# A change to a kernel

A Trainium2 kernel in raw Bass. Each change is traced through the code before it is run; then its result is given, and at the end why.

## The inputs

From the reference program:

~~~python
kernel_name = 'mk_vit_tower_d2_tok_img768_r4_787efd'
~~~

The reference program's inputs, by name, type and shape:

~~~text
x: float32 [64, 64, 64, 3]
L0_tok_W: float32 [768, 192]
L0_tok_b: float32 [192]
L0_tok_pos_emb: float32 [16, 192]
L0_attn_W_qkv: float32 [192, 576]
L0_attn_b_qkv: float32 [576]
L0_ffn_phi: float32 [4, 256, 192]
L0_ffn_w1: float32 [4, 192, 768]
L0_ffn_b1: float32 [4, 768]
L0_ffn_w2: float32 [4, 768, 192]
L0_ffn_b2: float32 [4, 192]
L1_attn_qA: float32 [192, 48]
L1_attn_qB: float32 [48, 192]
L1_attn_kA: float32 [192, 48]
L1_attn_kB: float32 [48, 192]
L1_attn_vA: float32 [192, 48]
L1_attn_vB: float32 [48, 192]
L1_attn_o_w: float32 [192, 192]
L1_ffn_Wg: float32 [192, 4]
L1_ffn_bg: float32 [4]
L1_ffn_Wge: float32 [4, 192, 8]
L1_ffn_bge: float32 [4, 8]
L1_ffn_W1: float32 [32, 192, 768]
L1_ffn_b1: float32 [32, 768]
L1_ffn_W2: float32 [32, 768, 192]
L1_ffn_b2: float32 [32, 192]
~~~

## The kernel

This version passes the check below. Parts that the changes do not touch are left out, as marked.

~~~python
import numpy as np
import concourse.bass as bass
from concourse import mybir
from contextlib import ExitStack
F32 = mybir.dt.float32
BF16 = mybir.dt.bfloat16
U32 = mybir.dt.uint32
I32 = mybir.dt.int32
ACT = mybir.ActivationFunctionType
ALU = mybir.AluOpType
AX = mybir.AxisListType
P = 128
IMAGES, PATCHES, D = 64, 16, 192
TOKENS = IMAGES * PATCHES
TILES = TOKENS // P
TILE_IMAGES = P // PATCHES
KD, NKD = 96, 2
PATCH_CHUNKS = 768 // P
EPS = 1e-5
BIG = float(2.0 ** 100)
# ... lines 21 to 23 left out
HC = HID // P
# ... lines 25 to 34 left out
MOE_TILES = (TOPK * TOKENS + EXPERTS * (P - 1)) // P
LANE_BITS = 7
KQ = 64
ROW = D + KQ + TOPK
TOPK_SHIFT = TOKENS.bit_length() - 1
class Chain:
    def __init__(self, eng, sem, base=0, turn=None):
        self.eng, self.sem, self.base, self.n, self.turn = eng, sem, base, 0, turn
    def after(self, ins):
        self.n += 1
        ins.then_inc(self.sem, 1)
        self.eng.wait_ge(self.sem, self.base + self.n)
        if self.turn is not None:
            self.eng.sem_inc(self.turn, 1)
class Scope(ExitStack):
    ended = []
    def __init__(self, nc, stage):
        super().__init__()
        self.nc, self.stage = nc, stage
    def sb(self, name, shape, dt=F32):
        return self.enter_context(self.nc.sbuf_tensor(f"{self.stage}_{name}", shape, dt))
    def ps(self, name, shape, dt=F32):
        return self.enter_context(self.nc.psum_tensor(f"{self.stage}_{name}", shape, dt))
    def sem(self, name):
        sem = self.nc.alloc_semaphore(f"{self.stage}_{name}")
        Scope.ended.append(sem)
        return sem
# ... lines 62 to 71 left out
def embed(nc, g, xT, tokW, pos_rows, tok_b_rows, loads, loaded):
    with Scope(nc, "emb") as s:
# ... lines 74 to 78 left out
        w_in = [s.sem(f"w_in{j}") for j in range(PATCH_CHUNKS)]
        rows_in, bias_ready, acc_ready, h_done = (s.sem(n) for n in ("rows_in", "bias_ready", "acc_ready", "h_done"))
# ... lines 81 to 108 left out
        def _(dve):
# ... lines 110 to 112 left out
            for i in range(TILES):
                dve.wait_ge(acc_ready, i + 1)
                dve.tensor_tensor(g.h[:, i, :], acc[i][:, 0:D], pos[:], ALU.add).then_inc(h_done, 1)
            dve.wait_ge(h_done, TILES)
def layernorm(nc, g, stage, banks=None, loads=(), loaded=None):
    with Scope(nc, stage) as s:
# ... lines 119 to 122 left out
        stats_ready, mv_ready, step, var_ready, sd_ready, xn_ready, t_ready, xnT_done = (
            s.sem(n) for n in ("stats_ready", "mv_ready", "step", "var_ready", "sd_ready", "xn_ready", "t_ready", "xnT_done"))
        block = s.block()
        @block.sync
        def _(sp):
            for dst, src in loads:
                sp.dma_start(dst, src).then_inc(loaded, 16)
        @block.vector
        def _(dve):
# ... lines 132 to 138 left out
            dve.tensor_scalar(ve[:], mv[:, :, 1], EPS, None, ALU.add).then_inc(var_ready, 1)
# ... lines 140 to 146 left out
            for i in range(TILES):
                dve.tensor_scalar(g.xn[:, i, :], g.h[:, i, :], r[:, i:i + 1], nmr[:, i:i + 1],
                                  ALU.mult, ALU.add).then_inc(xn_ready, 1)
        @block.tensor
        def _(pe):
            pe.wait_ge(g.ident_in, 16)
            keep_busy(pe, g, psT[-1], 16)
            for i in range(TILES):
                pe.wait_ge(xn_ready, i + 1)
                for k in range(NKD):
                    at = (i % 2 * NKD + k) * P
                    tr = pe.transpose(psT[i // 2][0:KD, at:at + P], g.xn[:, i, k * KD:(k + 1) * KD], g.ident[:])
                tr.then_inc(t_ready, 1)
        @block.scalar
        def _(act):
            act.wait_ge(var_ready, 1)
            act.activation(sd[:], ve[:], ACT.Sqrt).then_inc(sd_ready, 1)
            for j in range(TILES // 2):
                act.wait_ge(t_ready, 2 * j + 2)
                for k in range(NKD):
# ... lines 167 to 249 stand in the diff
    GROUP = 32
    GROUPS = P // GROUP
    def __init__(self, s, g, a):
        KM, PER, HEADS = self.KM, self.PER, self.HEADS
        self.w = s.sb("w", [KD, NKD, 3 * D])
        self.bias, self.hm, self.kbias = s.sb("bias", [KD, 4]), s.sb("hm", [KD, PER]), s.sb("kbias", [KD, 2 * PER])
        self.bv = s.sb("bv", [P, D])
        self.qT = s.sb("qT", [KM, 2, TOKENS])
        self.v = s.sb("v", [P, TILES, HEADS, self.GROUP])
        self.oT = s.sb("oT", [P, 2, HEADS * self.GROUP])
        self.centered, self.turned = (s.sb(n, [P, 2, HEADS, self.GROUP]) for n in ("centered", "turned"))
        self.probT = s.sb("probT", [P, 2, HEADS, P])
        self.top, self.rinv = (s.sb(n, [P, 2, HEADS]) for n in ("top", "rinv"))
        self.o = s.sb("o", [P, 2, D])
        self.kTm = [g.Dn[0:KM, 0:PER, :], g.CT[0:KM, 0:PER, :]]
        self.w_in, self.mask_in = s.sem("w_in"), s.sem("mask_in")
        self.loads = [(self.w[:], a["wqkv"]), (self.bias[:], a["bqk"]), (self.kbias[:], a["bk_heads"]), (self.hm[:], a["head_mask0"]),
                      (self.bv[:], a["bv_rows"])]
        self.mask_loads = [(self.qT[KD:KM, b, :], a["parity_q"]) for b in range(2)]
        self.mask_loads += [(self.kTm[b][KD:KM], a["parity_k"]) for b in range(2)]
def attention0(nc, g, t):
    DH, HEADS, PER, KM, GROUP, GROUPS = t.DH, t.HEADS, t.PER, t.KM, t.GROUP, t.GROUPS
    PARTS = (2, 3, 0, 1)
    EACH = PER + 1
    with Scope(nc, "at0") as s:
        banks = [s.ps(f"b{i}", [P, 512]) for i in range(8)]
        sc, qk, vp, (oT, ov) = banks[0:2], {2: banks[2], 3: banks[3], 0: banks[4], 1: banks[2]}, banks[5], banks[6:8]
        (qk_ready, qk_act, qk_dve, v_ready, v_done, zeroed, sc_ready, top_done, sub_done, turned, exp_done, oT_ready, oT_done, ov_ready, rinv_done,
         o_done, h_done) = (
            s.sem(n) for n in ("qk_ready", "qk_act", "qk_dve", "v_ready", "v_done", "zeroed", "sc_ready", "top_done", "sub_done",
# ... lines 280 to 282 left out
        def group(i, j):
            return slice(i * P + j * GROUP, i * P + (j + 1) * GROUP)
        def part(n):
            half = n // 4
            return PARTS[n % 4], half, slice(half * 512, (half + 1) * 512)
        @block.tensor
        def _(pe):
            pe.wait_ge(t.w_in, 16 * len(t.loads))
            def queries_and_keys(n):
                which, half, cols = part(n)
                if half > 0 and which == 2:
                    pe.wait_ge(qk_dve, EACH * half)
                if half > 0 and which in (0, 3):
                    pe.wait_ge(qk_act, EACH * half)
                if which == 1:
                    pe.wait_ge(qk_dve, EACH * half + PER)
# ... lines 299 to 302 left out
            def values(i):
                if i >= 1:
                    pe.wait_ge(v_done, i)
                for k in range(NKD):
                    mm = pe.matmul(vp[:, 0:D], g.xnT[:, k, i * P:(i + 1) * P], t.w[:, k, 2 * D:3 * D],
                                   start=(k == 0), stop=(k == NKD - 1))
                mm.then_inc(v_ready, 1)
            def scores(i):
                if i % 4 == 0:
                    pe.wait_ge(qk_act, EACH * (i // 4 + 1))
                    pe.wait_ge(qk_dve, EACH * (i // 4 + 1))
                if i >= 2:
                    pe.wait_ge(sub_done, i - 1)
                for b in range(2):
                    for j in range(GROUPS):
                        mm = pe.matmul(sc[i % 2][j * GROUP:(j + 1) * GROUP, b * PER * GROUP:(b + 1) * PER * GROUP],
                                       t.qT[:, b, group(i, j)], t.kTm[b][:, :, group(i, j)], start=True, stop=True)
                mm.then_inc(sc_ready, 1)
            def outputs(i):
                pe.wait_ge(exp_done, GROUPS * (i + 1))
                pe.wait_ge(v_done, i + 1)
                if i >= 1:
                    pe.wait_ge(oT_done, i)
                for h in range(HEADS):
                    rows = slice(h % GROUPS * GROUP, (h % GROUPS + 1) * GROUP)
                    mm = pe.matmul(oT[rows, h // GROUPS * P:(h // GROUPS + 1) * P], t.v[:, i, h, :], t.probT[:, i % 2, h, :],
                                   start=True, stop=True)
                mm.then_inc(oT_ready, 1)
            def turn(i):
# ... lines 332 to 334 left out
                for k in range(HEADS // GROUPS):
                    tr = pe.transpose(ov[:, k * P:(k + 1) * P], t.oT[:, i % 2, k * P:(k + 1) * P], g.ident[:])
# ... lines 337 to 362 left out
        def _(act):
            act.wait_ge(t.w_in, 16 * len(t.loads))
            def leave(n):
                act.wait_ge(qk_ready, n + 1)
                which, half, cols = part(n)
                if which == 0:
                    act.activation(t.qT[0:KD, 0, cols], qk[0][0:KD, :], ACT.Identity, bias=t.bias[:, 0:1]).then_inc(qk_act, 1)
                else:
                    for hd in range(PER):
                        act.activation(t.kTm[1][0:KD, hd, cols], qk[3][0:KD, :], ACT.Identity,
                                       bias=t.kbias[:, PER + hd:PER + hd + 1], scale=t.hm[:, hd:hd + 1]).then_inc(qk_act, 1)
            def leave_outputs(i):
                act.wait_ge(oT_ready, i + 1)
                if i >= 2:
                    act.wait_ge(ov_ready, i - 1)
                act.activation(t.oT[:, i % 2, :], oT[:, 0:HEADS * GROUP], ACT.Copy).then_inc(oT_done, 1)
# ... lines 379 to 381 left out
            for i in range(TILES):
# ... lines 383 to 385 left out
                for j in range(GROUPS):
                    rows = slice(j * GROUP, (j + 1) * GROUP)
# ... lines 388 to 404 left out
        def _(dve):
            dve.wait_ge(t.w_in, 16 * len(t.loads))
            def leave(n):
                dve.wait_ge(qk_ready, n + 1)
                which, half, cols = part(n)
                if which == 1:
                    dve.tensor_scalar(t.qT[0:KD, 1, cols], qk[1][0:KD, :], t.bias[:, 1:2], None, ALU.add).then_inc(qk_dve, 1)
                for hd in range(PER if which == 2 else 0):
                    dve.tensor_scalar(t.kTm[0][0:KD, hd, cols], qk[2][0:KD, :], t.bias[:, 2:3], t.hm[:, hd:hd + 1],
                                      ALU.add, ALU.mult).then_inc(qk_dve, 1)
            def leave_values(i):
                dve.wait_ge(v_ready, i + 1)
                dve.tensor_tensor(t.v[:, i, :, 0:DH], vp[:, 0:D].rearrange("p (h d) -> p h d", h=HEADS),
                                  t.bv[:].rearrange("p (h d) -> p h d", h=HEADS), ALU.add).then_inc(v_done, 1)
            def center(i):
                view = sc[i % 2][:, 0:HEADS * GROUP].rearrange("p (h c) -> p h c", h=HEADS)
                dve.wait_ge(sc_ready, i + 1)
                dve.tensor_reduce(t.top[:, i % 2, :], view, AX.X, ALU.max).then_inc(top_done, 1)
                dve.wait_ge(top_done, i + 1)
                dve.tensor_tensor(t.centered[:, i % 2], view, t.top[:, i % 2, :].unsqueeze(2).to_broadcast([P, HEADS, GROUP]),
                                  ALU.subtract).then_inc(sub_done, 1)
                dve.wait_ge(sub_done, i + 1)
                if i >= 2:
                    dve.wait_ge(exp_done, GROUPS * (i - 1))
                dve.transpose(t.turned[:, i % 2], t.centered[:, i % 2]).then_inc(turned, 1)
            def finish(i):
                view = ov[:, 0:HEADS * GROUP].rearrange("p (h d) -> p h d", h=HEADS)
                dve.wait_ge(ov_ready, i + 1)
                dve.reciprocal(t.rinv[:, i % 2, :], view[:, :, DH]).then_inc(rinv_done, 1)
                if i >= 2:
                    dve.wait_ge(h_done, i - 1)
                dve.wait_ge(rinv_done, i + 1)
                dve.tensor_tensor(t.o[:, i % 2, :].rearrange("p (h d) -> p h d", h=HEADS), view[:, :, 0:DH],
                                  t.rinv[:, i % 2, :].unsqueeze(2).to_broadcast([P, HEADS, DH]), ALU.mult).then_inc(o_done, 1)
            leave(0)
            leave_values(0)
            leave(3)
            leave_values(1)
            center(0)
            center(1)
            leave_values(2)
            leave_values(3)
            for i in range(TILES):
                if i == 0:
                    leave(4)
                    leave(7)
                if i == 2:
                    for j in range(TILES // 2, TILES):
                        leave_values(j)
                if i + 2 < TILES:
                    center(i + 2)
                if i >= 1:
# ... lines 457 to 617 stand in the diff
        ze = s.sb("ze", [P, 2, SLOT_E])
        lg, ex = (s.sb(n, [P, 2, ALL_SLOTS]) for n in ("lg", "ex"))
        dmax, dsum = (s.sb(n, [P, 2, SLOT_CHUNKS, TILE_IMAGES]) for n in ("dmax", "dsum"))
        cl = s.ps("cl", [P, 2, 2, 512])
        dl = s.ps("dl", [P, 2, 512])
        tp = s.ps("tp", [P, 2, 512])
        step, cl_ready, lg_ready, cmax_ready, cexp_ready, rz_ready, cw_ready, tp_ready, ct_done, dl_ready, dsub_ready, dexp_ready, \
            dsum_ready, dn_done = (
            s.sem(n) for n in ("step", "cl_ready", "lg_ready", "cmax_ready", "cexp_ready", "rz_ready", "cw_ready", "tp_ready",
                               "ct_done", "dl_ready", "dsub_ready", "dexp_ready", "dsum_ready", "dn_done"))
        block = s.block()
        def chunks(bank):
            return bank[:].rearrange("p a (c t) -> p (a c) t", c=SLOT_CHUNKS // 2)
        def tile(x, i):
            return x[:, :, i * P:(i + 1) * P]
        def by_image(x):
# ... lines 634 to 637 left out
        def _(pe):
            pe.wait_ge(g.phi_in, 16)
            def transposed(bank, src, ready):
                for c in range(SLOT_CHUNKS):
                    tr = pe.transpose(chunks(bank)[:, c, :], src[:, c * P:(c + 1) * P], g.ident[:])
                tr.then_inc(ready, 1)
# ... lines 644 to 696 left out
        def _(dve):
# ... lines 698 to 704 left out
            def maximum(i):
                dve.wait_ge(lg_ready, i + 1)
                dve.tensor_reduce(nmax[:, i % 2:i % 2 + 1], lg[:, i % 2], AX.X, ALU.max, negate=True).then_inc(cmax_ready, 1)
# ... lines 708 to 730 left out
def load_image(sp, pieces, n, G, dT, arrived):
    for at, copies in RUNS:
        rows = slice(at * PATCHES, (at + copies) * PATCHES)
        k = RUNS.index((at, copies))
        tokens = bass.ds(n * PATCHES, PATCHES)
        same = pieces[tokens, k:k + 1, SLOT_E * HID:].to_broadcast([PATCHES, copies, ALL_SLOTS])
# ... lines 737 to 739 left out
def hidden_pieces(nc, g, Dn, b1, b2_rows, pieces, b_dram):
    WIDE = SLOT_E * HID
    ALL = WIDE + ALL_SLOTS
    with Scope(nc, "hid") as s:
# ... lines 744 to 748 left out
        b_in, step, g_ready, one, rest1, two, three, b_done, g_out = (
# ... lines 750 to 837 left out
def slot_experts(nc, g, CT, zn, pieces, b_dram):
    OPS, WIDTH, BANKS, DEEP = 6, 1024, 2, 3
# ... lines 840 to 845 left out
    with Scope(nc, "sle") as s:
# ... lines 847 to 855 left out
        U = ((up[:, 0, 0:CUT], 0, CUT), (up[:, 1, 0:HID - CUT], CUT, HID - CUT))
        yps = up[:, 1, HID - CUT:HID - CUT + D]
        cw_zero, cw_ready, hid_ready, gelu_done, mix_done, y_ready, y_left, turn, step, h_done = (
            s.sem(n) for n in ("cw_zero", "cw_ready", "hid_ready", "gelu_done", "mix_done", "y_ready", "y_left", "turn", "step", "h_done"))
# ... lines 860 to 989 left out
            def finish(c, t):
                ht = g.h[:, bass.ds(t, 1), :].rearrange("p o d -> p (o d)")
                for e in range(SLOT_E):
                    op = dve.scalar_tensor_tensor(acc[:] if e < SLOT_E - 1 else ht, b2[:, e, :],
                                                  zn[:, bass.ds(t, 1), e:e + 1].rearrange("p o e -> p (o e)"),
                                                  acc[:], ALU.mult, ALU.add)
                    if e < SLOT_E - 1:
                        c.after(op)
                op.then_inc(h_done, 1)
# ... lines 999 to 1018 left out
def route(nc, g, a, rt, xn_dram, others):
    SETS = TILES * G1 + TILES
# ... lines 1021 to 1035 left out
        rows, free, row_sum = s.sb("rows", [P, MOE_TILES]), s.sb("free", [P, MOE_TILES]), s.sb("row_sum", [P, 2 * MOE_TILES])
# ... lines 1037 to 1042 left out
        top = s.sb("top", [P, SETS])
        ev = s.sb("ev", [P, SETS])
        share = s.sb("share", [P, 2, SETS])
        part = s.sb("part", [P, 2, 2, TILES, G1])
        gate = s.sb("gate", [P, 2, 2, TILES])
        both = s.sb("both", [P, SETS, E1])
# ... lines 1049 to 1058 left out
        c_in, lg_ready, ones_ready, diff_ready, exp_ready, sel_ready, pos_ready, in_ready, step = (
            s.sem(n) for n in ("c_in", "lg_ready", "ones_ready", "diff_ready", "exp_ready", "sel_ready", "pos_ready",
                               "in_ready", "step"))
# ... lines 1062 to 1064 left out
        loads = [(wg[:], a["wgate"]), (bg[:], a["bgate_rows"]), (tri[:], a["tri"]),
                 (order[:], a["order8"]), (tri32[:].rearrange("p a b -> p (a b)"), a["tri32"]), (steps[:], a["steps"]),
                 (tile_lane[:], a["tile_no"]), (lane[:], a["lane"]), (row_tile[:], a["row_tile"]), (row_lane[:], a["row_lane"]),
                 (spare[:], a["spare"]), (own_tile[:], a["own_tile"]),
                 (rt.b1[:].rearrange("p e c -> p (e c)"), a["B1"]), (rt.b2[:], a["B2"])]
# ... lines 1070 to 1212 left out
def expert_tiles(nc, g, a, rt, xn_dram, out, others):
    DEEP, BODY = 3, 9
    ROUNDS = MOE_TILES // BODY
    sums = [out, *others]
    with Scope(nc, "ext") as s:
        w1 = s.sb("w1", [P, DEEP, HC + HC // 2, P])
        w2 = s.sb("w2", [P, DEEP, HC, D])
        bias = s.sb("bias", [P, DEEP, HC])
# ... lines 1221 to 1233 left out
        xi_ready, yi_ready, xp_ready, xT_done, picked_ready, gate_done, hid_ready, bias_done, gelu_done, y_ready, y_done, turn, step = (
            s.sem(n) for n in ("xi_ready", "yi_ready", "xp_ready", "xT_done", "picked_ready", "gate_done", "hid_ready", "bias_done",
                               "gelu_done", "y_ready", "y_done", "turn", "step"))
        share_ready, shareT_done, b2_ready, h_done, first_out, merged = (
            s.sem(n) for n in ("share_ready", "shareT_done", "b2_ready", "h_done", "first_out", "merged"))
# ... lines 1239 to 1270 left out
        def _(pe):
# ... lines 1272 to 1303 left out
            def tile(t, p, r, first, last):
                if first and p == 0:
                    transpose_x(0, 0, 0)
                if not (last and p == BODY - 1):
                    transpose_x(t + 1, (p + 1) % BODY, r + (p + 1) // BODY)
                up(t, p, r, first)
                if not (first and p == 0):
                    down(t - 1, (p - 1) % BODY, r + (p - 1) // BODY)
            for j in range(2):
                tr = pe.transpose(hp[0][:, 0, j * P:(j + 1) * P], rt.share[:, 4 * j:4 * j + 4, :].rearrange("p i e -> p (i e)"), g.ident[:])
            tr.then_inc(share_ready, 1)
            pe.wait_ge(shareT_done, 1)
            for i in range(TILES):
                rows = slice(32 * (i % 4), 32 * (i % 4) + 32)
# ... lines 1318 to 1322 left out
        def _(act):
# ... lines 1324 to 1328 left out
            def gelu(t, p, r, first, last):
# ... lines 1330 to 1338 left out
                for c in range(HC):
                    act.activation(H[:, q, c, :], hp[q][:, c % 2, (c // 2) * P:(c // 2 + 1) * P], ACT.Gelu,
                                   bias=bias[:, q, c:c + 1]).then_inc(gelu_done, 1)
# ... lines 1342 to 1367 left out
            def tile(t, p, r, first, last):
                if first and p == 0:
                    leave_x(0, 0, True)
                if not (last and p == BODY - 1):
                    leave_x(t + 1, (p + 1) % BODY, first and p + 1 < BODY)
                if not last:
                    dve.wait_ge(x_in[p], 16 * r + 16)
                    index(0, t + BODY, p)
                if not (first and p == 0):
                    leave_y(t - 1, (p - 1) % BODY, r + (p - 1) // BODY, first and p <= DEEP)
# ... lines 1378 to 1413 left out
            def tile(t, p, r, first, last):
                if not last:
                    pool.wait_ge(xp_ready, t + 1)
                    pool.wait_ge(gate_done, t + 1)
                    gather(t + BODY, p)
                if not (first and p == 0):
                    scatter(t - 1, (p - 1) % BODY, r + (p - 1) // BODY, first and p <= DEEP, last and p > 0)
                if last and p == BODY - DEEP + 1:
                    for q in range(1, DEEP):
                        pool.wait_ge(y_out[q], 16 * (MOE_TILES // DEEP - 1))
                    merge(1, 2)
# ... lines 1425 to 1446 left out
def build(nc, a, out):
    Scope.ended = []
    with Scope(nc, "vit") as s:
# ... lines 1450 to 1452 left out
        g.xnT = s.sb("xnT", [KD, NKD, TOKENS])
        g.ident = s.sb("ident", [P, P])
        g.g_out = [nc.alloc_semaphore(f"pieces_out{i}") for i in range(2)]
# ... lines 1456 to 1459 left out
        with Scope(nc, "keep") as kept:
# ... lines 1461 to 1466 left out
            g.rows_in, g.ones = kept.sem("rows_in"), kept.sem("ones")
            g.image_in = [kept.sem(f"image_in{i}") for i in range(4)]
# ... lines 1469 to 1484 left out
def layouts(x, L0_tok_W, L0_tok_b, L0_tok_pos_emb, L0_attn_W_qkv, L0_attn_b_qkv, L0_ffn_phi, L0_ffn_w1, L0_ffn_b1,
# ... lines 1486 to 1489 left out
    rows = lambda v: c(np.broadcast_to(np.asarray(v).reshape(1, -1), (P, np.asarray(v).size)))
    x = np.asarray(x)
    patches = x.reshape(IMAGES, 4, 16, 4, 16, 3).transpose(0, 1, 3, 2, 4, 5).reshape(TOKENS, 768)
    a = {}
    a["xT"] = c(patches.T.reshape(PATCH_CHUNKS, P, TOKENS).transpose(1, 0, 2))
    a["tokW"] = c(np.asarray(L0_tok_W).reshape(PATCH_CHUNKS, P, D).transpose(1, 0, 2))
    a["pos_rows"] = c(np.tile(np.asarray(L0_tok_pos_emb), (TILE_IMAGES, 1)))
    a["tok_b_rows"] = rows(L0_tok_b)
    a["ident"] = np.eye(P, dtype=np.float32)
    a["wqkv"] = kd(L0_attn_W_qkv)
    bq = np.asarray(L0_attn_b_qkv)
    a["bqk"] = c(bq[0:2 * D].reshape(4, KD).T)
    a["bv_rows"] = rows(bq[2 * D:])
    a["bk_heads"] = np.zeros((KD, 2, 6), np.float32)
    for d in range(KD):
        a["bk_heads"][d, :, d // 16] = a["bqk"][d, 2:4]
# ... lines 1506 to 1522 stand in the diff
    a["w2"] = c(np.asarray(L0_ffn_w2).reshape(SLOT_E, HID // 32, 32, D).transpose(0, 2, 1, 3).reshape(P, HID // 32, D))
    a["b2_rows"] = rows(L0_ffn_b2)
    rank = np.asarray(L1_attn_qA).shape[1]
    both = np.zeros((D, 64 + rank), np.float32)
    both[:, :rank], both[:, 64:] = np.asarray(L1_attn_qA), np.asarray(L1_attn_kA)
    a["qkA"] = kd(both)
    a["qkB"] = np.zeros((64 + rank, 2, D), np.float32)
    a["qkB"][:rank, 0], a["qkB"][64:, 1] = np.asarray(L1_attn_qB), np.asarray(L1_attn_kB)
    a["vA"], a["vB"] = kd(L1_attn_vA), c(np.asarray(L1_attn_vB))
    a["o_w"] = kd(L1_attn_o_w)
    hd = 32
    inv = np.float32(1.0) / np.float32(10000.0) ** (np.arange(0, hd, 2, dtype=np.float32) / np.float32(hd))
    fr = np.outer(np.arange(PATCHES, dtype=np.float32), inv).astype(np.float32)
    emb = np.concatenate([fr, fr], -1)
    table = lambda f: c(np.tile(f(emb).astype(np.float32).T, (3, 512 // PATCHES)))
    a["cosT"], a["sinT"] = table(np.cos), table(np.sin)
# ... lines 1539 to 1568 left out
~~~

## The check

Each version is built for the chip and then run in the instruction-level simulator with its race detector on. The run must end, and the outputs must be finite and agree with the reference within bounds. A version can fail by a data race, a semaphore race, a deadlock, NaN or inf, wrong values, a read of memory that it has not written, or a refusal by the build. The simulator fills memory that was never written with NaN and refuses most reads of bytes that still belong to an earlier tile.

## Change 1, to the kernel above

~~~diff
--- before.py
+++ after.py
@@ -167,83 +167,6 @@
                     src = psT[j][0:KD, :].rearrange("p (i k c) -> p i k c", i=2, k=NKD)[:, :, k, :]
                     dst = g.xnT[:, k, 2 * j * P:(2 * j + 2) * P].rearrange("p (i c) -> p i c", i=2)
                     act.activation(dst, src, ACT.Copy).then_inc(xnT_done, 1)
-HEADS_U = 6
-KEYS_DEEP = 3
-class Attend:
-    def __init__(self, s, g, units, scale, rows, heads_per_group):
-        self.s, self.g, self.units, self.scale = s, g, units, scale
-        self.qT = s.sb("qT", [rows, 2, TOKENS])
-        self.kT = s.sb("kT", [KD, 2, TOKENS])
-        self.kTm = s.sb("kTm", [rows, KEYS_DEEP, HEADS_U, P])
-        self.hm = s.sb("hm", [KD, heads_per_group])
-        self.v = s.sb("v", [P, TILES, D])
-        self.nmax, self.rsum, self.rinv = (s.sb(n, [P, 2, HEADS_U]) for n in ("nmax", "rsum", "rinv"))
-        self.prob = s.sb("prob", [P, 2, HEADS_U, P])
-        self.probT = s.sb("probT", [P, 2, HEADS_U, P])
-        self.sc = [s.ps(f"sc{i}", [P, 2, 512]) for i in range(2)]
-        self.pt = [s.ps(f"pt{i}", [P, 512]) for i in range(2)]
-        self.av = [s.ps(f"av{i}", [P, 512]) for i in range(2)]
-        (self.km_pool, self.km_dve, self.sc_ready, self.max_raw, self.max_ready, self.exp_done, self.rinv_ready,
-         self.pt_ready, self.ptc_act, self.ptc_dve, self.av_ready, self.av_done) = (
-            s.sem(n) for n in ("km_pool", "km_dve", "sc_ready", "max_raw", "max_ready", "exp_done", "rinv_ready",
-                               "pt_ready", "ptc_act", "ptc_dve", "av_ready", "av_done"))
-    def scores(self, pe, u, operands):
-        pe.wait_ge(self.km_pool, u + 1)
-        pe.wait_ge(self.km_dve, u + 1)
-        if u >= 2:
-            pe.wait_ge(self.exp_done, HEADS_U * (u - 1))
-        for b in range(2):
-            q, k = operands(u, b)
-            mm = pe.matmul(self.sc[u % 2][:, b, 0:3 * P], q, k, start=True, stop=True)
-        mm.then_inc(self.sc_ready, 1)
-    def transposes(self, pe, u):
-        if u >= 1:
-            pe.wait_ge(self.ptc_act, u)
-            pe.wait_ge(self.ptc_dve, u)
-        for hd in range(HEADS_U):
-            tr = pe.transpose(self.pt[hd // 4][:, (hd % 4) * P:(hd % 4 + 1) * P], self.prob[:, u % 2, hd, :], self.g.ident[:])
-        tr.then_inc(self.pt_ready, 1)
-    def wait_values(self, pe, u):
-        pe.wait_ge(self.ptc_act, u + 1)
-        pe.wait_ge(self.ptc_dve, u + 1)
-        if u >= 2:
-            pe.wait_ge(self.av_done, u - 1)
-    def exps(self, act, u, heads):
-        if heads[0] == 0:
-            act.wait_ge(self.max_ready, u + 1)
-            if u >= 2:
-                act.wait_ge(self.pt_ready, u - 1)
-                act.wait_ge(self.rinv_ready, u - 1)
-        for hd in heads:
-            act.activation(self.prob[:, u % 2, hd, :], self.sc[u % 2][:, hd // 3, (hd % 3) * P:(hd % 3 + 1) * P], ACT.Exp,
-                           bias=self.nmax[:, u % 2, hd:hd + 1], scale=self.scale,
-                           accum_out=self.rsum[:, u % 2, hd:hd + 1]).then_inc(self.exp_done, 1)
-    def leave_act(self, act, u):
-        act.wait_ge(self.pt_ready, u + 1)
-        if u >= 2:
-            act.wait_ge(self.av_ready, u - 1)
-        act.activation(self.probT[:, u % 2, 0:4, :], self.pt[0][:].rearrange("p (h c) -> p h c", h=4), ACT.Copy
-                       ).then_inc(self.ptc_act, 1)
-    def leave_dve(self, dve, u):
-        dve.wait_ge(self.pt_ready, u + 1)
-        if u >= 2:
-            dve.wait_ge(self.av_ready, u - 1)
-        dve.tensor_copy(self.probT[:, u % 2, 4:6, :], self.pt[1][:, 0:2 * P].rearrange("p (h c) -> p h c", h=2)
-                        ).then_inc(self.ptc_dve, 1)
-    def maximum(self, dve, u):
-        dve.wait_ge(self.sc_ready, u + 1)
-        if u >= 2:
-            dve.wait_ge(self.exp_done, HEADS_U * (u - 1))
-        b = u % 2
-        dve.tensor_reduce(self.nmax[:, b, :].rearrange("p (a h) -> p a h", a=2),
-                          self.sc[b][:, :, 0:3 * P].rearrange("p a (h c) -> p a h c", h=3), AX.X, ALU.max, negate=True
-                          ).then_inc(self.max_raw, 1)
-        dve.wait_ge(self.max_raw, u + 1)
-        dve.tensor_scalar(self.nmax[:, b, :], self.nmax[:, b, :], self.scale, None, ALU.mult).then_inc(self.max_ready, 1)
-    def inverse(self, dve, u):
-        dve.wait_ge(self.exp_done, HEADS_U * (u + 1))
-        dve.reciprocal(self.rinv[:, u % 2, :], self.rsum[:, u % 2, :]).then_inc(self.rinv_ready, 1)
-        dve.wait_ge(self.rinv_ready, u + 1)
 class Attention0:
     DH, HEADS, PER = 16, 12, 6
     KM = KD + 2
@@ -457,161 +380,279 @@
                     finish(i - 1)
             finish(TILES - 1)
 def attention1(nc, g, a):
-    DH, GH, RANK = 32, 3, 48
+    DH, HEADS, PER, RANK = 32, 6, 3, 48
     QK_RANK = 64 + RANK
-    KM = KD + TILE_IMAGES + PATCHES
-    UNITS = TILES
+    GROUP = 32
+    GROUPS = P // GROUP
+    KM = KD + 2 + PATCHES
+    HALVES = 2
+    SCALE = 1.0 / float(np.sqrt(DH))
     with Scope(nc, "at1") as s:
         wa, wva = s.sb("wa", [KD, NKD, QK_RANK]), s.sb("wva", [KD, NKD, RANK])
         wb, wvb = s.sb("wb", [QK_RANK, 2, D]), s.sb("wvb", [RANK, D])
         wr = s.sb("wr", [QK_RANK, 2, D])
         ow = s.sb("ow", [KD, NKD, D])
+        hm = s.sb("hm", [KD, PER])
         low, low_v = s.sb("low", [QK_RANK, TOKENS]), s.sb("low_v", [RANK, TOKENS])
         cosT, sinT = (s.sb(n, [KD, 512]) for n in ("cosT", "sinT"))
         rope = s.sb("rope", [KD, 2, 2, 512])
+        qT, kT = s.sb("qT", [KM, 2, TOKENS]), s.sb("kT", [KD, 2, TOKENS])
+        kTm = s.sb("kTm", [KM, 2, PER, TOKENS])
+        v = s.sb("v", [P, TILES, D])
+        centered, prob, turned = (s.sb(n, [P, 2, HEADS, GROUP]) for n in ("centered", "prob", "turned"))
+        probT = s.sb("probT", [P, 2, HEADS, P])
+        top, rsum, rinv = (s.sb(n, [P, 2, HEADS]) for n in ("top", "rsum", "rinv"))
         oT = s.sb("oT", [KD, 2, 2, P])
-        t = Attend(s, g, UNITS, 1.0 / float(np.sqrt(DH)), KM, GH)
-        w_in, rot_ready, low_ready, low_done, qk_ready, cs_done, rope_done, v_ready, v_done, oT_ready, o_ready, prob_ready, step = (
-            s.sem(n) for n in ("w_in", "rot_ready", "low_ready", "low_done", "qk_ready", "cs_done", "rope_done", "v_ready",
-                               "v_done", "oT_ready", "o_ready", "prob_ready", "step"))
-        banks = [t.sc[0][:, 0], t.sc[0][:, 1], t.sc[1][:, 0], t.sc[1][:, 1], t.pt[0][:], t.pt[1][:], t.av[0][:], t.av[1][:]]
-        loads = [(ow[:], a["o_w"]), (t.hm[:], a["head_mask1"]), (cosT[:], a["cosT"]), (sinT[:], a["sinT"])]
-        loads += [(wa[:], a["qkA"]), (wb[:], a["qkB"]), (wva[:], a["vA"]), (wvb[:], a["vB"])]
-        loads += [(t.qT[KD:KM, b, :], a["mask_q"]) for b in range(2)]
-        loads += [(t.kTm[KD:KM, b, :, :], a["mask_k"]) for b in range(KEYS_DEEP)]
-        layernorm(nc, g, "ln2", banks[0:4], loads, w_in)
+        banks = [s.ps(f"b{i}", [P, 512]) for i in range(8)]
+        ring, sc, ov, pr = (banks[0:2], banks[2:4]), banks[4:6], banks[6], banks[7]
+        w_in, mask_in, rot_ready, low_ready, low_done, qk_ready, cs_done, rope_done, keys_done, v_ready, v_done, zeroed = (
+            s.sem(n) for n in ("w_in", "mask_in", "rot_ready", "low_ready", "low_done", "qk_ready", "cs_done", "rope_done", "keys_done",
+                               "v_ready", "v_done", "zeroed"))
+        sc_ready, top_done, sub_done, exp_done, sum_done, inv_done, norm_done, turn_done, placed_act, placed_pool, ov_ready, ov_done, pr_ready, h_done = (
+            s.sem(n) for n in ("sc_ready", "top_done", "sub_done", "exp_done", "sum_done", "inv_done", "norm_done", "turn_done", "placed_act",
+                               "placed_pool", "ov_ready", "ov_done", "pr_ready", "h_done"))
+        loads = [(wa[:], a["qkA"]), (wva[:], a["vA"]), (wb[:], a["qkB"]), (cosT[:], a["cosT"]), (sinT[:], a["sinT"]),
+                 (hm[:], a["head_mask1"]), (wvb[:], a["vB"]), (ow[:], a["o_w"])]
+        mask_loads = [(qT[KD:KM, b, :], a["group_q"]) for b in range(2)] + [(kTm[KD:KM, b, :, :], a["group_k"]) for b in range(2)]
+        layernorm(nc, g, "ln2", banks[0:4], loads + mask_loads, w_in)
         block = s.block()
-        def keys(eng, u, heads, sem):
-            if u >= KEYS_DEEP:
-                eng.wait_ge(t.sc_ready, u - KEYS_DEEP + 1)
-            for j in heads:
-                op = eng.tensor_scalar(t.kTm[0:KD, u % KEYS_DEEP].rearrange("p (g h) c -> p g h c", g=2)[:, :, j, :],
-                                       t.kT[:, :, u * P:(u + 1) * P], t.hm[:, j:j + 1], None, ALU.mult)
-            op.then_inc(sem, 1)
-        parts = [(x, grp, half) for x in range(2) for grp in range(2) for half in range(2)]
+        PARTS = ((1, 0), (1, 1), (0, 0), (0, 1))
+        parts = [(x, grp, half) for half in range(HALVES) for x, grp in PARTS]
+        def cols(half):
+            return slice(half * 512, (half + 1) * 512)
+        def group(i, j):
+            return slice(i * P + j * GROUP, i * P + (j + 1) * GROUP)
         @block.tensor
         def _(pe):
-            pe.wait_ge(w_in, 16 * len(loads))
+            pe.wait_ge(w_in, 16 * len(loads + mask_loads))
+            def lower(half):
+                if half > 0:
+                    pe.wait_ge(cs_done, 2 * len(PARTS) * half)
+                for n, (first, bank) in enumerate(((wa, sc[0]), (wva, sc[1])) if half == 0 else ((wa, ring[0][0]), (wva, ring[0][1]))):
+                    for k in range(NKD):
+                        mm = pe.matmul(bank[0:first.shape[2], :], first[:, k, :], g.xnT[:, k, cols(half)],
+                                       start=(k == 0), stop=(k == NKD - 1))
+                    mm.then_inc(low_ready, 1)
+            def part(n):
+                x, grp, half = parts[n]
+                pe.wait_ge(low_done, 2 * half + (1 if half == 0 else 2))
+                if n >= 2:
+                    pe.wait_ge(cs_done, 2 * (n - 1))
+                for bank, m in zip(ring[n % 2], (wb, wr)):
+                    mm = pe.matmul(bank[0:KD, :], m[:, x, grp * KD:(grp + 1) * KD], low[:, cols(half)], start=True, stop=True)
+                mm.then_inc(qk_ready, 1)
+            def values(half):
+                pe.wait_ge(low_done, 2 * half + 2)
+                if half > 0:
+                    pe.wait_ge(cs_done, 2 * len(parts))
+                for n, bank in enumerate((ov, pr) if half == 0 else ring[0]):
+                    for j in range(2):
+                        i = 4 * half + 2 * n + j
+                        mm = pe.matmul(bank[:, j * D:(j + 1) * D], low_v[:, i * P:(i + 1) * P], wvb[:], start=True, stop=True)
+                    mm.then_inc(v_ready, 1)
+            def scores(i):
+                half = i // 4
+                pe.wait_ge(keys_done, 2 * PER * (half + 1))
+                pe.wait_ge(rope_done, len(PARTS) * (half + 1))
+                if i < 2:
+                    pe.wait_ge(low_done, 2)
+                else:
+                    pe.wait_ge(sub_done, i - 1)
+                for b in range(2):
+                    for j in range(GROUPS):
+                        mm = pe.matmul(sc[i % 2][j * GROUP:(j + 1) * GROUP, b * PER * GROUP:(b + 1) * PER * GROUP],
+                                       qT[:, b, group(i, j)], kTm[:, b, :, group(i, j)], start=True, stop=True)
+                mm.then_inc(sc_ready, 1)
+            def outputs(i):
+                pe.wait_ge(v_done, i // 2 + 1)
+                if i == 0:
+                    pe.wait_ge(v_done, 2)
+                else:
+                    pe.wait_ge(ov_done, i)
+                pe.wait_ge(placed_act, 2 * (i + 1))
+                pe.wait_ge(placed_pool, 2 * (i + 1))
+                for h in range(HEADS):
+                    grp, j = h // PER, h % PER
+                    mm = pe.matmul(ov[j * DH:(j + 1) * DH, grp * P:(grp + 1) * P], v[:, i, h * DH:(h + 1) * DH], probT[:, i % 2, h, :],
+                                   start=True, stop=True)
+                mm.then_inc(ov_ready, 1)
+            def project(i):
+                pe.wait_ge(ov_done, i + 1)
+                if i >= 1:
+                    pe.wait_ge(h_done, i)
+                for k in range(NKD):
+                    mm = pe.matmul(pr[:, 0:D], oT[:, i % 2, k, :], ow[:, k, :], start=(k == 0), stop=(k == NKD - 1))
+                mm.then_inc(pr_ready, 1)
+            lower(0)
+            pe.wait_ge(rot_ready, 4)
             for n in range(4):
-                first, half = (wa, wva)[n // 2], n % 2
-                for k in range(NKD):
-                    mm = pe.matmul(banks[n][0:first.shape[2], :], first[:, k, :], g.xnT[:, k, half * 512:(half + 1) * 512],
-                                   start=(k == 0), stop=(k == NKD - 1))
-                mm.then_inc(low_ready, 1)
-            pe.wait_ge(rot_ready, 4)
-            for n, (x, grp, half) in enumerate(parts):
-                pe.wait_ge(low_done, min(2 * n + 2, 4))
-                if n >= 4:
-                    pe.wait_ge(cs_done, 2 * (n - 3))
-                for r, m in enumerate((wb, wr)):
-                    mm = pe.matmul(banks[2 * (n % 4) + r][0:KD, :], m[:, x, grp * KD:(grp + 1) * KD],
-                                   low[:, half * 512:(half + 1) * 512], start=True, stop=True)
-                mm.then_inc(qk_ready, 1)
-            for i in range(TILES):
-                pe.wait_ge(cs_done, 2 * (5 + i // 2))
-                pe.matmul(banks[i][:, 0:D], low_v[:, i * P:(i + 1) * P], wvb[:], start=True, stop=True).then_inc(v_ready, 1)
-            def operands(u, b):
-                return t.qT[:, b, u * P:(u + 1) * P], t.kTm[:, u % KEYS_DEEP, 3 * b:3 * b + 3, :]
-            def values(u):
-                t.wait_values(pe, u)
-                for hd in range(HEADS_U):
-                    grp, j = hd // GH, hd % GH
-                    mm = pe.matmul(t.av[u % 2][j * DH:(j + 1) * DH, grp * P:(grp + 1) * P], t.v[:, u, hd * DH:(hd + 1) * DH],
-                                   t.probT[:, u % 2, hd, :], start=True, stop=True)
-                mm.then_inc(t.av_ready, 1)
-            def project(u):
-                pe.wait_ge(oT_ready, u + 1)
-                for k in range(NKD):
-                    mm = pe.matmul(t.av[u % 2][:, 256:256 + D], oT[:, u % 2, k, :], ow[:, k, :],
-                                   start=(k == 0), stop=(k == NKD - 1))
-                mm.then_inc(o_ready, 1)
-            pe.wait_ge(v_done, TILES)
-            t.scores(pe, 0, operands)
-            t.scores(pe, 1, operands)
-            for u in range(UNITS):
-                if u + 2 < UNITS:
-                    t.scores(pe, u + 2, operands)
-                pe.wait_ge(prob_ready, u + 1)
-                t.transposes(pe, u)
-                if u >= 2:
-                    project(u - 2)
-                if u >= 1:
-                    values(u - 1)
-            project(UNITS - 2)
-            values(UNITS - 1)
-            project(UNITS - 1)
+                part(n)
+            values(0)
+            scores(0)
+            scores(1)
+            lower(1)
+            part(4)
+            part(5)
+            scores(2)
+            part(6)
+            part(7)
+            scores(3)
+            values(1)
+            for i in range(TILES):
+                if i + 4 < TILES:
+                    scores(i + 4)
+                outputs(i)
+                if i >= 1:
+                    project(i - 1)
+            project(TILES - 1)
         @block.scalar
         def _(act):
-            for n in range(4):
-                dst, half = (low, low_v)[n // 2], n % 2
-                act.wait_ge(low_ready, n + 1)
-                act.activation(dst[:, half * 512:(half + 1) * 512], banks[n][0:dst.shape[0], :], ACT.Copy).then_inc(low_done, 1)
-            for i in range(TILES):
-                act.wait_ge(v_ready, i + 1)
-                act.activation(t.v[:, i, :], banks[i][:, 0:D], ACT.Copy).then_inc(v_done, 1)
-            def leave_values(u):
-                act.wait_ge(t.av_ready, u + 1)
-                if u >= 2:
-                    act.wait_ge(o_ready, u - 1)
-                act.activation(oT[:, u % 2, :, :], t.av[u % 2][0:KD, 0:2 * P].rearrange("p (g c) -> p g c", g=2), ACT.Copy
-                               ).then_inc(oT_ready, 1)
-            t.exps(act, 0, range(HEADS_U))
-            for u in range(UNITS):
-                if u >= 2:
-                    leave_values(u - 2)
-                if u + 1 < UNITS:
-                    t.exps(act, u + 1, range(HEADS_U // 2))
-                t.leave_act(act, u)
-                if u + 1 < UNITS:
-                    t.exps(act, u + 1, range(HEADS_U // 2, HEADS_U))
-            leave_values(UNITS - 2)
-            leave_values(UNITS - 1)
+            def leave_low(half):
+                for n, (dst, bank) in enumerate(((low, sc[0]), (low_v, sc[1])) if half == 0 else ((low, ring[0][0]), (low_v, ring[0][1]))):
+                    act.wait_ge(low_ready, 2 * half + n + 1)
+                    act.activation(dst[:, cols(half)], bank[0:dst.shape[0], :], ACT.Copy).then_inc(low_done, 1)
+            def keys(n):
+                x, grp, half = parts[n]
+                act.wait_ge(rope_done, n + 1)
+                for j in range(PER):
+                    act.activation(kTm[0:KD, grp, j, cols(half)], kT[:, grp, cols(half)], ACT.Copy, scale=hm[:, j:j + 1]).then_inc(keys_done, 1)
+            def leave_values(half):
+                for n, bank in enumerate((ov, pr) if half == 0 else ring[0]):
+                    act.wait_ge(v_ready, 2 * half + n + 1)
+                    i = 4 * half + 2 * n
+                    act.activation(v[:, i:i + 2, :], bank[:, 0:2 * D].rearrange("p (i d) -> p i d", i=2), ACT.Copy).then_inc(v_done, 1)
+            def exp(i):
+                act.wait_ge(sub_done, i + 1)
+                if i >= 2:
+                    act.wait_ge(norm_done, i - 1)
+                act.activation(prob[:, i % 2], centered[:, i % 2], ACT.Exp, scale=SCALE).then_inc(exp_done, 1)
+            def place(i):
+                act.wait_ge(turn_done, i + 1)
+                if i >= 2:
+                    act.wait_ge(ov_ready, i - 1)
+                for j in range(2):
+                    rows = slice(j * GROUP, (j + 1) * GROUP)
+                    act.activation(probT[rows, i % 2, :, rows], turned[rows, i % 2], ACT.Copy).then_inc(placed_act, 1)
+            def leave_outputs(i):
+                act.wait_ge(ov_ready, i + 1)
+                if i >= 2:
+                    act.wait_ge(pr_ready, i - 1)
+                act.activation(oT[:, i % 2], ov[0:KD, 0:2 * P].rearrange("p (g c) -> p g c", g=2), ACT.Copy).then_inc(ov_done, 1)
+            act.wait_ge(w_in, 16 * len(loads + mask_loads))
+            leave_low(0)
+            keys(0)
+            keys(1)
+            leave_values(0)
+            act.wait_ge(zeroed, 1)
+            leave_low(1)
+            exp(0)
+            exp(1)
+            keys(4)
+            place(0)
+            keys(5)
+            exp(2)
+            place(1)
+            exp(3)
+            leave_values(1)
+            for i in range(TILES):
+                if i + 4 < TILES:
+                    exp(i + 4)
+                leave_outputs(i)
+                if i + 2 < TILES:
+                    place(i + 2)
         @block.gpsimd
         def _(pool):
-            pool.wait_ge(rope_done, len(parts))
-            pool.wait_ge(w_in, 16 * len(loads))
-            for u in range(UNITS):
-                keys(pool, u, (0,), t.km_pool)
+            pool.memset(probT[:], 0.0).then_inc(zeroed, 1)
+            pool.wait_ge(w_in, 16 * len(loads + mask_loads))
+            for x in range(2):
+                src = wb[:, x, :].rearrange("p (h r d) -> p h r d", h=HEADS, r=2)
+                dst = wr[:, x, :].rearrange("p (h r d) -> p h r d", h=HEADS, r=2)
+                pool.tensor_scalar(dst[:, :, 0, :], src[:, :, 1, :], -1.0, None, ALU.mult).then_inc(rot_ready, 1)
+                pool.tensor_copy(dst[:, :, 1, :], src[:, :, 0, :]).then_inc(rot_ready, 1)
+            def turn_part(n):
+                x, grp, half = parts[n]
+                dst = (qT[0:KD] if x == 0 else kT[:])[:, grp, cols(half)]
+                pool.wait_ge(cs_done, 2 * n + 2)
+                if n >= 5:
+                    pool.wait_ge(placed_pool, 2 * min(n - 4, 2))
+                pool.tensor_tensor(dst, rope[:, n % 2, 0, :], rope[:, n % 2, 1, :], ALU.add).then_inc(rope_done, 1)
+            def place(i):
+                pool.wait_ge(turn_done, i + 1)
+                if i >= 2:
+                    pool.wait_ge(ov_ready, i - 1)
+                for j in range(2, GROUPS):
+                    rows = slice(j * GROUP, (j + 1) * GROUP)
+                    if i < 2 and j == 2:
+                        pool.wait_ge(rope_done, len(PARTS) + i + 1)
+                    elif i > 0 or j > 2:
+                        pool.wait_ge(placed_pool, 2 * i + j - 2)
+                    if i == 2 and j == 2:
+                        pool.wait_ge(rope_done, len(parts))
+                    pool.tensor_copy(probT[rows, i % 2, :, rows], turned[rows, i % 2]).then_inc(placed_pool, 1)
+            for n in range(len(PARTS)):
+                turn_part(n)
+            pool.wait_ge(zeroed, 1)
+            turn_part(4)
+            place(0)
+            turn_part(5)
+            place(1)
+            turn_part(6)
+            turn_part(7)
+            for i in range(2, TILES):
+                place(i)
         @block.vector
         def _(dve):
-            c = Chain(dve, step)
-            dve.wait_ge(w_in, 16 * len(loads))
-            for x in range(2):
-                src = wb[:, x, :].rearrange("p (h r d) -> p h r d", h=HEADS_U, r=2)
-                dst = wr[:, x, :].rearrange("p (h r d) -> p h r d", h=HEADS_U, r=2)
-                dve.tensor_scalar(dst[:, :, 0, :], src[:, :, 1, :], -1.0, None, ALU.mult).then_inc(rot_ready, 1)
-                dve.tensor_copy(dst[:, :, 1, :], src[:, :, 0, :]).then_inc(rot_ready, 1)
-            for n, (x, grp, half) in enumerate(parts):
-                dst = (t.qT[0:KD] if x == 0 else t.kT[:])[:, grp, half * 512:(half + 1) * 512]
+            dve.wait_ge(w_in, 16 * len(loads + mask_loads))
+            def rotate(n):
                 dve.wait_ge(qk_ready, n + 1)
                 if n >= 2:
                     dve.wait_ge(rope_done, n - 1)
-                dve.tensor_tensor(rope[:, n % 2, 0, :], banks[2 * (n % 4)][0:KD, :], cosT[:], ALU.mult).then_inc(cs_done, 1)
-                dve.tensor_tensor(rope[:, n % 2, 1, :], banks[2 * (n % 4) + 1][0:KD, :], sinT[:], ALU.mult).then_inc(cs_done, 1)
-                dve.wait_ge(cs_done, 2 * n + 2)
-                dve.tensor_tensor(dst, rope[:, n % 2, 0, :], rope[:, n % 2, 1, :], ALU.add).then_inc(rope_done, 1)
-            def finish(u):
-                dve.wait_ge(o_ready, u + 1)
-                dve.tensor_tensor(g.h[:, u, :], g.h[:, u, :], t.av[u % 2][:, 256:256 + D], ALU.add).then_inc(t.av_done, 1)
-            dve.wait_ge(rope_done, len(parts))
-            for u in range(KEYS_DEEP):
-                keys(dve, u, (1, 2), t.km_dve)
-                if u >= 1:
-                    t.maximum(dve, u - 1)
-            for u in range(UNITS):
-                if u + KEYS_DEEP < UNITS:
-                    keys(dve, u + KEYS_DEEP, (1, 2), t.km_dve)
-                t.inverse(dve, u)
-                dve.tensor_tensor(t.prob[:, u % 2], t.prob[:, u % 2], t.rinv[:, u % 2, :].unsqueeze(2).to_broadcast([P, HEADS_U, P]),
-                                  ALU.mult).then_inc(prob_ready, 1)
-                if u + 2 < UNITS:
-                    t.maximum(dve, u + 2)
-                t.leave_dve(dve, u)
-                if u >= 2:
-                    finish(u - 2)
-            finish(UNITS - 2)
-            finish(UNITS - 1)
-            dve.wait_ge(t.av_done, UNITS)
+                for bank, table, r in zip(ring[n % 2], (cosT, sinT), range(2)):
+                    dve.tensor_tensor(rope[:, n % 2, r, :], bank[0:KD, :], table[:], ALU.mult).then_inc(cs_done, 1)
+            def center(i):
+                view = sc[i % 2][:, 0:HEADS * GROUP].rearrange("p (h c) -> p h c", h=HEADS)
+                dve.wait_ge(sc_ready, i + 1)
+                dve.tensor_reduce(top[:, i % 2, :], view, AX.X, ALU.max).then_inc(top_done, 1)
+                dve.wait_ge(top_done, i + 1)
+                if i >= 2:
+                    dve.wait_ge(exp_done, i - 1)
+                dve.tensor_tensor(centered[:, i % 2], view, top[:, i % 2, :].unsqueeze(2).to_broadcast([P, HEADS, GROUP]),
+                                  ALU.subtract).then_inc(sub_done, 1)
+            def normalize(i):
+                dve.wait_ge(exp_done, i + 1)
+                dve.tensor_reduce(rsum[:, i % 2, :], prob[:, i % 2], AX.X, ALU.add).then_inc(sum_done, 1)
+                dve.wait_ge(sum_done, i + 1)
+                dve.reciprocal(rinv[:, i % 2, :], rsum[:, i % 2, :]).then_inc(inv_done, 1)
+                dve.wait_ge(inv_done, i + 1)
+                dve.tensor_tensor(prob[:, i % 2], prob[:, i % 2], rinv[:, i % 2, :].unsqueeze(2).to_broadcast([P, HEADS, GROUP]),
+                                  ALU.mult).then_inc(norm_done, 1)
+                dve.wait_ge(norm_done, i + 1)
+                if i >= 2:
+                    dve.wait_ge(placed_act, 2 * (i - 1))
+                    dve.wait_ge(placed_pool, 2 * (i - 1))
+                dve.transpose(turned[:, i % 2], prob[:, i % 2]).then_inc(turn_done, 1)
+            def finish(i):
+                dve.wait_ge(pr_ready, i + 1)
+                dve.tensor_tensor(g.h[:, i, :], g.h[:, i, :], pr[:, 0:D], ALU.add).then_inc(h_done, 1)
+            for n in range(len(PARTS)):
+                rotate(n)
+            center(0)
+            center(1)
+            rotate(4)
+            normalize(0)
+            rotate(5)
+            normalize(1)
+            center(2)
+            rotate(6)
+            rotate(7)
+            center(3)
+            for i in range(TILES):
+                if i + 2 < TILES:
+                    normalize(i + 2)
+                if i + 4 < TILES:
+                    center(i + 4)
+                finish(i)
+            dve.wait_ge(h_done, TILES)
 def slot_weights(nc, g, CT, Dn, zn):
     with Scope(nc, "slw") as s:
         nmax, zsum, rz = (s.sb(n, [P, 2]) for n in ("nmax", "zsum", "rz"))
@@ -1506,17 +1547,14 @@
     a["bk_heads"] = a["bk_heads"].reshape(KD, 12)
     own = (np.arange(TOKENS)[None, :] // PATCHES % 2 == np.arange(2)[:, None]).astype(np.float32)
     a["parity_q"] = c(own)
+    n = np.arange(TOKENS)[None, :] % PATCHES
+    a["group_q"] = c(np.concatenate([own, (n == np.arange(PATCHES)[:, None]).astype(np.float32)]))
+    late = np.concatenate([1 - own, (n > np.arange(PATCHES)[:, None]).astype(np.float32)]) * np.float32(-BIG)
+    a["group_k"] = c(np.broadcast_to(late[:, None, :], (2 + PATCHES, 3, TOKENS)))
     a["parity_k"] = c(np.broadcast_to(((1 - own) * np.float32(-BIG))[:, None, :], (2, 6, TOKENS)))
     p = np.arange(KD)
     a["head_mask0"] = (p[:, None] // 16 == np.arange(6)[None, :]).astype(np.float32)
     a["head_mask1"] = (p[:, None] // 32 == np.arange(3)[None, :]).astype(np.float32)
-    q = np.arange(P)
-    a["mask_q"] = c(np.tile(np.concatenate([
-        (q[None, :] // PATCHES == np.arange(8)[:, None]), (q[None, :] % PATCHES == np.arange(16)[:, None])
-    ]).astype(np.float32), (1, TILES)))
-    mk = np.concatenate([(q[None, :] // PATCHES != np.arange(8)[:, None]),
-                         (q[None, :] % PATCHES > np.arange(16)[:, None])]).astype(np.float32) * np.float32(-BIG)
-    a["mask_k"] = c(np.broadcast_to(mk[:, None, :], (24, 6, P)))
     a["phi"] = kd(np.asarray(L0_ffn_phi).reshape(ALL_SLOTS, D).T)
     a["w1"] = kd(np.asarray(L0_ffn_w1).transpose(1, 0, 2).reshape(D, SLOT_E * HID))
     a["b1"] = c(np.asarray(L0_ffn_b1).reshape(P, SLOT_E * HID // P))
~~~

### Trace

1. Hunks in order.
- Hunk 1 removes `HEADS_U`, `KEYS_DEEP` and class `Attend` with its semaphores. The new `attention1` defines its own `HEADS`, and no printed line still uses the removed names.
- Hunk 2 rewrites `attention1`. New SBUF: `hm`, `qT` [114,2,1024], `kT`, `kTm` [114,2,3,1024], `v`, `centered`, `prob`, `turned`, `probT`, `top`, `rsum`, `rinv`. PSUM: `ring` = banks 0-1 and 2-3, `sc` = 4-5, `ov` = 6, `pr` = 7. All four engine programs are new.
- Hunk 3 adds `group_q` [18,1024] and `group_k` [18,3,1024] and drops `mask_q` and `mask_k`.

2. Build. `KM` = 96+2+16 = 114, so rows 96..113 match the 18 mask rows. `w_in` counts 12 DMAs and every engine waits for 192; `mask_in` is unused. SBUF per partition in this scope: `qT` 8, `kT` 8, `kTm` 24, `v` 6, `probT` 6, `oT` 2, `low` and `low_v` 8, `rope` 8, tables 4, three softmax tiles 4.5, weights about 7 KiB. The old `kTm` was 9 KiB and the old `prob` 6 KiB, so growth is about 14 KiB. No total is formed. GpSimd touches only SBUF tiles. Matmul outputs start at partitions 0, 32, 64, 96 and span at most 512 columns. The semaphore count goes from 25 to 26.

3. Progress. Does any wait form a cycle?
- PE `lower(1)` needs `cs_done` 8, which comes from `rotate(0..3)`.
- `part(4)` needs `low_done` 4. ACT reaches `leave_low(1)` after `leave_values(0)`.
- `part(6)` needs `cs_done` 10 from `rotate(4)`, and `part(7)` needs 12 from `rotate(5)`.
- `rotate(6)` needs `rope_done` 5 from `turn_part(4)`. `rotate(7)` needs 6 from `turn_part(5)`, which follows Pool `place(0)` and so `normalize(0)` and `exp(0)`.
- ACT `keys(5)` needs `rope_done` 6 as well.
- In the loop, `scores(4)` needs `keys_done` 12, `rope_done` 8 and `sub_done` 3. `exp(4)` needs `center(4)` and `norm_done` 3; `normalize(2)` comes first on DVE and needs only `exp(2)` and `place(0)`.
- `place(2)` needs `ov_ready` 1 from `outputs(0)`, issued right after `scores(4)`.
- Last trip: `outputs(7)` needs 16 from each of `placed_act` and `placed_pool`, which is 8 times 2.

No cycle appears.

4. PSUM reuse.
- Banks 4 and 5 are read by `leave_low(0)`, and `scores(0)` waits `low_done` 2. `scores(i)` waits `sub_done` i-1, and that subtract follows `top_done`.
- `lower(1)` into banks 0-1 waits `cs_done` 8. `part(4)` into the same banks waits `low_done` 4. `values(1)` waits `cs_done` 16.
- `ov` and `pr` are first filled by `values(0)`, and `outputs(0)` waits `v_done` 2 before reuse. Later `outputs(i)` waits `ov_done` i and `project(i)` waits `h_done` i.
- `outputs(4)` needs `v_done` 3 and `outputs(6)` needs 4, matching tiles 4-5 and 6-7.

Each reuse of a bank has a direct wait.

5. Cross-engine SBUF.
- `wr` is written by Pool and PE waits `rot_ready` 4.
- The `rope` slot is rewritten after `rope_done` n-1.
- `kT` columns of half 0 and half 1 are disjoint.
- `probT` is zeroed once; ACT and Pool both wait `zeroed`. Diagonal blocks are rewritten after `ov_ready` i-1.
- `turned` is rewritten after both `placed` counts reach 2(i-1).
- `oT` is rewritten after `pr_ready` i-1.

The counts hold on every trip.

6. `prob` slot reuse by ACT. `exp(i)` has `act.wait_ge(sub_done, i + 1)` and, for i ≥ 2, `act.wait_ge(norm_done, i - 1)`, then writes `prob[:, i % 2]`. In `normalize(i-2)` the multiply raises `norm_done`. After it, `dve.transpose(turned[:, i % 2], prob[:, i % 2]).then_inc(turn_done, 1)` still reads that slot. Is that read complete before `exp(i)` writes? `norm_done` does not cover it, so another ACT wait must.
- `exp(2)`: ACT ran `place(0)` earlier, with `turn_done` 1. Closed.
- `exp(3)`: after `place(1)`, `turn_done` 2. Closed.
- `exp(4)` is the first call in loop trip i=0, before `place(2)`. ACT has seen only `turn_done` 2, while the transpose of `normalize(2)` is the third increment.
- `exp(5)` comes in trip 1, and trip 0 issued only `place(2)`, so ACT has `turn_done` 3 and needs 4. The same holds for `exp(6)` and `exp(7)`.

7. The remaining path for `exp(4)` is `sub_done` 5. DVE runs `normalize(2)` and then `center(4)`: transpose, wait `sc_ready` 5, reduce, wait `top_done` 5, wait `exp_done` 3, subtract. No wait on `turn_done` lies between them. `scores(4)` waits `sub_done` 3, `rope_done` 8 and `keys_done` 12, and none of these waits for that transpose. The only link is that the reduce and the subtract follow the transpose on the DVE queue.

The Trainium skill page "PSUM — Partial Sum Buffer" calls the VectorE queue strict FIFO, which is a statement on issue. "VectorE: DVE Perf Modes" says the drain is no visibility fence, though it reports that one intervening DVE instruction removed the stale read it measured. Here the transpose is a reader and two DVE instructions follow it, the second behind a wait for the first to complete. So the link is plausible on the chip, but no semaphore on the transpose itself reaches ACT before the write. The suspicion stays open.

8. Related same-engine places.
- `top` slot rewrite in `center(i)`: `sc_ready` i+1 follows PE's wait on `sub_done` i-1. Closed.
- `rsum` and `rinv` rewrite: `normalize(i-2)` waited `inv_done` and `norm_done` itself.
- `centered` rewrite waits `exp_done` i-1.
- Counters such as `cs_done`, `keys_done` and `placed_act` each have one producing engine. Waits on partial counts follow that engine's sequence, and Pool serialises its own with added waits.
- `scores(0)` waits `keys_done` 6 and `rope_done` 4, which covers the `qT` parts n=2,3.

9. Values. Scores have queries on partitions and keys of the same 32-token group on the free axis. The mask rows add -BIG for the other image and for later patches, as the old `mask_k` did. The diagonal stays unmasked, so the maximum is finite and `exp` of a masked entry is 0. The DVE transpose works in 32×32 blocks, giving keys on partitions and queries on the free axis. These are placed on the diagonal of a zeroed `probT`. `ov` rows j·32 and columns grp·128 give feature grp·96 + j·32 + d, matching `ow[:, k, :]`. Only written regions are read, for example `sc` columns 0:192, `ov` rows 0:96 in `leave_outputs`, bank rows 0:112 and 0:48 in `leave_low`. The arithmetic agrees with the removed code.

10. Weighing. Build, progress, values and first writes close. The one open place is the write of `prob[:, 0]` by `exp(4)` against the read by the transpose of `normalize(2)`, repeated for tiles 5 to 7. The wait names `norm_done`, the instruction before the last reader, and only DVE queue order covers the gap. The detector is expected to report this as a data race. A pass would follow if it counts the later `sub_done` increment as completing earlier DVE work.

Verdict before the run: it fails with a data race (chance of passing: 45 in 100).

### Result

The version passed the check. It also gave the right result on a Trainium2 chip.

## Why change 1 passed

A near version failed with a data race:

~~~text
RaceCondition: Serialization hazard (Pool instruction with Q7 core 4 reading SBUF partitions 64-79 then Pool instruction with Q7 core 0 reading SBUF partitions 64-79): the earlier instruction is Pool instruction #103 and engine Pool is only synchronized with Pool instructions through #102 when the current instruction issues; two Q7 cores both reading, or both writing, the same 16 SBUF partitions at the same time can corrupt data and hang the Pool engine (seen on trn2 hardware). Make the Pool engine wait for the earlier instruction's completion before it issues the current one.
Earlier instruction:
[cut]
~~~

From that version to this one:

~~~diff
--- before.py
+++ after.py
@@ -574,4 +574,6 @@
                 dst = (qT[0:KD] if x == 0 else kT[:])[:, grp, cols(half)]
                 pool.wait_ge(cs_done, 2 * n + 2)
+                if n >= 5:
+                    pool.wait_ge(placed_pool, 2 * min(n - 4, 2))
                 pool.tensor_tensor(dst, rope[:, n % 2, 0, :], rope[:, n % 2, 1, :], ALU.add).then_inc(rope_done, 1)
             def place(i):
@@ -581,4 +583,10 @@
                 for j in range(2, GROUPS):
                     rows = slice(j * GROUP, (j + 1) * GROUP)
+                    if i < 2 and j == 2:
+                        pool.wait_ge(rope_done, len(PARTS) + i + 1)
+                    elif i > 0 or j > 2:
+                        pool.wait_ge(placed_pool, 2 * i + j - 2)
+                    if i == 2 and j == 2:
+                        pool.wait_ge(rope_done, len(parts))
                     pool.tensor_copy(probT[rows, i % 2, :, rows], turned[rows, i % 2]).then_inc(placed_pool, 1)
             for n in range(len(PARTS)):
~~~

The fragile place is Pool, where `turn_part` and `place` alternate. The rule comes from the message: two Q7 cores may not both read, or both write, the same 16 partitions at once. Cores count from the operand's start partition, so `turn_part` (start 0, `rope` rows 0-95) puts core 4 on 64-79, and the `j == 2` copy in `place` (start 64) puts core 0 there.

That matches the message: core 4 first, then core 0. The pair is likely `turn_part(4)` as #103 and the first copy of `place(0)`, whose only own wait was `turn_done` 1. That wait implies `rope_done` 4 through `scores(0)`, not 5.

`pool.wait_ge(rope_done, len(PARTS) + i + 1)` asks for 5 and 6 at i = 0, 1, and `pool.wait_ge(rope_done, len(parts))` asks for 8 at i = 2. In the reverse order, `pool.wait_ge(placed_pool, 2 * min(n - 4, 2))` asks for 2, 4, 4 at n = 5, 6, 7; failure without that line alone is not run.

`exp(4)` to `exp(7)` are covered by `act.wait_ge(sub_done, i + 1)`, raised by a DVE instruction issued after the transpose of `prob`. The checker likely counts earlier DVE work as complete with it, as its wording "through #102" suggests. The Trainium skill page "PSUM — Partial Sum Buffer" states strict FIFO queues, not VectorE completion order; the chip result was right.

The trace in hindsight. Step 7 found the covering link, then kept it open because "no semaphore on the transpose itself reaches ACT", and step 10 forecast a race. It assumed, unchecked, that each reader needs its own increment. The passing version has exactly these lines and nothing was reported. The removed `keys` showed otherwise: on DVE with heads `(1, 2)`, only the last `tensor_scalar` carried `op.then_inc(sem, 1)`, and PE read both results after waiting on `km_dve`. That passing code was evidence on the checker, not on the chip.

No step visited the real risk. Step 8 said only "Pool serialises its own with added waits", without asking what they guard or counting them. The claim was also too wide: consecutive `turn_part` calls, such as n = 6 and 7, have no wait on each other; they share start partition 0, so each core stays on its own partitions. Comparing start partition 0 in `turn_part` with 64 in `place` would have shown two cores on partitions 64-79. The semaphore and space counts of step 2 and the wait values of steps 3, 4 and 6 recount correctly.

To carry over. When a change interleaves Pool instructions with different start partitions over overlapping partitions, count the cores from each start and check for a completion wait at every switch, in both orders. Before calling a buffer reuse a race, check whether the last reader is a compute instruction and the writer waits on the increment of a later compute instruction of its engine; the checker accepted that here for DVE.
